# A change to a kernel

A Trainium2 kernel in raw Bass. Each change is traced through the code before it is run; then its result is given, and at the end why.

## The inputs

From the reference program:

~~~python
kernel_name = 'mk_gnn_resnorm_d4_gnn_r32_4e3367'
~~~

The reference program's inputs, by name, type and shape:

~~~text
x: float32 [3125, 128]
src: int32 [103125]
dst: int32 [103125]
edge_attr_32: float32 [103125, 32]
edge_type_50: int32 [103125]
L0_gnn_W: float32 [128, 128]
L0_gnn_att_src: float32 [4, 32]
L0_gnn_att_dst: float32 [4, 32]
L0_gnn_bias: float32 [128]
L0_gnn_bn_gamma: float32 [128]
L0_gnn_bn_beta: float32 [128]
L0_gnn_ln_gamma: float32 [128]
L0_gnn_ln_beta: float32 [128]
L0_gnn_res_W: float32 [128, 128]
L0_gnn_res_b: float32 [128]
L0_gnn_bnres_gamma: float32 [128]
L0_gnn_bnres_beta: float32 [128]
L1_gnn_W: float32 [128, 128]
L1_gnn_b: float32 [128]
L1_gnn_gamma: float32 [128]
L1_gnn_beta: float32 [128]
L2_gnn_bases: float32 [4, 128, 128]
L2_gnn_comps: float32 [50, 4]
L2_gnn_alpha: float32 [50, 1]
L3_gnn_W1: float32 [160, 256]
L3_gnn_b1: float32 [256]
L3_gnn_g1: float32 [256]
L3_gnn_be1: float32 [256]
L3_gnn_W2: float32 [256, 128]
L3_gnn_b2: float32 [128]
L3_gnn_Wu: float32 [256, 128]
L3_gnn_bu: float32 [128]
L3_gnn_gu: float32 [128]
L3_gnn_beu: float32 [128]
~~~

## The kernel

This version passes the check below. Parts that the changes do not touch are left out, as marked.

~~~python
from contextlib import ExitStack
import concourse.bass as bass
from concourse import mybir
F32 = mybir.dt.float32
BF16 = mybir.dt.bfloat16
F16 = mybir.dt.float16
I32 = mybir.dt.int32
ALU = mybir.AluOpType
ACT = mybir.ActivationFunctionType
AX_X = mybir.AxisListType.X
ENG = mybir.EngineType
P = 128
N, E, D = 3125, 103125, 128
HEADS, HC = 4, 32
EDIM, HID = 32, 256
REL, BASES = 50, 4
NT = -(-N // P)
LAST = N - (NT - 1) * P
NPAD = NT * P
PAD_NODE = NPAD - 1
ET = -(-E // P)
SLOTS = ET + NT - 1
SG = -(-SLOTS // P)
SPAD = SG * P
RING = 10
HALF = RING // 2
ITER = SLOTS // RING
assert ITER * RING == SLOTS
GROUP = HALF
GROUPS = SLOTS // GROUP
LONG = 4
LRING = LONG * GROUP
assert GROUPS * GROUP == SLOTS
RING3 = 3 * RING
ITER3 = SLOTS // RING3 - 1
ADD_AHEAD = 22
EDGE_AHEAD = ADD_AHEAD + 2
BATCH3 = RING3 // 2
INV_STEPS, INV_PER_SLOT, INV_SLOTS = 14, 3, 5
POSITIONS = 10
MS = 5
EXT3 = HID + EDIM
EDGE3 = EXT3 + EDIM
ROW3 = EDGE3 + 1
NACC = 5
TRASH = NPAD
ACC_ROWS = NPAD + P
BIG = 1e30
EPS = 1e-5
STAGES = ["slots_made", "base_max", "att_made", "rows_made", "base_scale", "a_zeros", "edge_values",
# ... lines 51 to 53 left out
STAGE = {name: n + 1 for n, name in enumerate(STAGES)}
VECS = ["att_src", "att_dst", "bias", "bn_g", "bn_b", "ln_g", "ln_b", "res_b", "bnres_g", "bnres_b",
        "b_l1", "g_l1", "be_l1", "bu", "gu", "beu"]
def gnn_stack(nc, x, src_t, dst_t, typ_t, attr_t, W0, resW, vec, W1T, bases, comps, alpha, W1x, W1e, b1, g1, be1,
              W2, b2, Wu, out):
    with ExitStack() as ctx:
        def sb(name, shape, dt=F32):
            return ctx.enter_context(nc.sbuf_tensor(name, shape, dt))
        def sem(name):
            return ctx.enter_context(nc.semaphore(name))
        events = {}
        def ev(name):
            if name not in events:
                events[name] = sem(name)
            return events[name]
        h_dram = nc.dram_tensor("h_dram", (NPAD, D), F32, kind="Internal").ap()
        rows_dram = [nc.dram_tensor(f"rows_dram{k}", (SPAD * P,), F16 if k == 2 else BF16, kind="Internal").ap() for k in range(3)]
        g_dram = nc.dram_tensor("g_dram", (P, SLOTS, D), F32, kind="Internal").ap()
        p_dram = nc.dram_tensor("p_dram", (NPAD, ROW3), F32, kind="Internal").ap()
        slot_dram = [nc.dram_tensor(f"slot_dram{k}", (SPAD, 1), I32, kind="Internal").ap() for k in range(3)]
        acc_dram = [nc.dram_tensor(f"acc_dram{k}", (ACC_ROWS, D), F32, kind="Internal").ap() for k in range(NACC)]
        X = sb("X", [P, NT, D])
        H = sb("H", [P, NT, D])
        ACCB = sb("ACCB", [P, NT * HID])
        T12 = sb("T12", [P, SPAD * 8])
# ... lines 79 to 82 left out
        ACC3 = ACCB[:, 0:NT * HID].rearrange("p (t f) -> p t f", f=HID)
        ARENA = sb("ARENA", [P, SPAD * 21])
        def carve(buf, at, *dims):
            n = 1
            for d in dims:
                n *= d
            names = "abcd"[:len(dims)]
            return buf[:, at:at + n].rearrange("p (" + " ".join(names) + ") -> p " + " ".join(names),
                                               **dict(zip(names[1:], dims[1:])))
        AS = carve(ARENA, 0, SPAD, 4)
        ADAS = carve(ARENA, SPAD * 4, SPAD, 8)
        EXF = carve(ARENA, SPAD * 12, SPAD, 9)
        DR, SR, TR, DL, HI, LO, VALID, FIRST = [carve(ARENA, SPAD * (12 + k), SG, P) for k in range(8)]
        RI = T12[:, 0:3 * SPAD].bitcast(I32).rearrange("p (k g l) -> p k g l", k=3, l=P)
        HII = T12[:, 3 * SPAD:4 * SPAD].bitcast(I32).rearrange("p (g l) -> p g l", l=P)
        ROWB = carve(T12[:, SPAD * 5:SPAD * 6].bitcast(BF16), 0, 2, SG, P)
        ROWH = carve(T12[:, SPAD * 6:SPAD * 6 + SPAD // 2].bitcast(F16), 0, SG, P)
        spread = ACCB[:, 0:6 * HALF * P].bitcast(BF16)
        BCAST = carve(spread, 0, 2, 2, HALF * P)
        OTLO = carve(spread, 4 * HALF * P, 2, HALF, P)
        OTDST = carve(spread, 6 * HALF * P, 2, HALF, P)
        HIA = carve(spread, 8 * HALF * P, 2, HALF, NT)
        PICK = carve(ACCB, 6 * HALF * P, HALF, NT, HEADS)
        LOA0 = carve(T12[:, 0:HALF * P].bitcast(BF16), 0, 2, HALF, P)
        HIA0 = carve(T12[:, HALF * P:HALF * P + HALF * NT + 3].bitcast(BF16), 0, 2, HALF, NT)
        VT, AT = carve(T12, 0, SG, HEADS, P), carve(T12, SPAD * 4, SG, HEADS, P)
        FT = carve(ACCB, 0, SG, HEADS, P)
        MT = carve(ACCB, 0, SPAD, HEADS)
        FIRSTC = T12[:, SPAD * 4:SPAD * 5]
        R_FM, R_LM, R_FD, R_LD, R_LINK, R_W = [ARENA[0:HEADS, SPAD * (12 + k):SPAD * (13 + k)] for k in (1, 2, 3, 4, 5, 8)]
        R_CF, R_CB, R_A = [ACCB[0:HEADS, SPAD * (4 + k):SPAD * (5 + k)] for k in range(3)]
        R_OUT = R_LD
        COEF = carve(ARENA, 0, SPAD, BASES)
        YP = [carve(ARENA[:, o:o + NT * 2 * D].bitcast(F16), 0, NT, BASES * D)
              for o in (SPAD * 4, SPAD * 4 + NT * 2 * D)]
        l1r = SPAD * 4
        OHT = carve(ARENA[:, l1r:l1r + RING * 64].bitcast(BF16), 0, 2, HALF, P)
        OTT = carve(ARENA[:, l1r + RING * 64:l1r + RING * 128].bitcast(BF16), 0, 2, HALF, P)
        SRCROWS = carve(ARENA[:, l1r + RING * 128:l1r + RING * 192].bitcast(F16), 0, 2, HALF * P)
        JUNK = carve(ARENA, l1r + RING * 192, 2, P)
        DUP = carve(ARENA, SPAD * 8, SPAD)
        FIRSTSRC = carve(ARENA, SPAD * 9, SPAD)
        l2r = SPAD * 4 + NT * BASES * D
        OH01 = carve(ACCB, 0, RING, P)
        GX = carve(ACCB, RING * P, LRING, P)
        OH2 = carve(ACCB[:, 3 * MS * P:3 * MS * P + MS * P // 2].bitcast(F16), 0, MS, P)
        OT2 = carve(ACCB[:, 4 * MS * P:5 * MS * P].bitcast(F16), 0, MS, 2, P)
        EQ = carve(ACCB, 0, MS, P)
        MSG2 = carve(ACCB, MS * P, 2, MS, P)
        SRCH = ARENA[:, l2r + 8 * P:l2r + 8 * P + SPAD // 2].bitcast(F16)
        assert l2r + 8 * P + SPAD // 2 <= SPAD * 20
        PN = carve(ARENA, 0, NT, ROW3)
        HC3 = carve(ARENA, 0, RING3, ROW3)
        l3r = RING3 * ROW3
        ZB = carve(ARENA, l3r, MS, HID)
        GE = carve(ARENA, l3r + MS * HID, MS, HID)
        l3r += 2 * MS * HID
        AEW = carve(ARENA, l3r, BATCH3, EDIM)
        l3r += BATCH3 * EDIM
        OHX = carve(ARENA, l3r, 2, MS, P)
        assert NT <= RING3 and l3r + 2 * MS * P <= SPAD * 20
        W1XT = carve(T12, NT * D, 2, P)
        B1T = carve(T12, NT * D + 2 * P, 2, P)
        W1ET = carve(T12, NT * D + 4 * P, 2, EDIM)
        DLC = sb("DLC", [P, SPAD], BF16)
        HIC = sb("HIC", [P, SPAD], BF16)
        LOC = sb("LOC", [P, SPAD], BF16)
        SRC = sb("SRC", [P, SPAD])
        SRCI = sb("SRCI", [P, SPAD], I32)
        TYC = sb("TYC", [P, SPAD], BF16)
        SCI = ARENA[:, SPAD * 20:SPAD * 21].bitcast(I32)
        ttab = sb("ttab", [1, 3, SPAD], I32)
        iota = sb("iota", [P, P])
        iotab = sb("iotab", [P, P], BF16)
        pcol = sb("pcol", [P, 1])
# ... lines 158 to 163 left out
        VEC = sb("VEC", [P, len(VECS), D])
# ... lines 165 to 181 left out
        ADN = sb("ADN", [P, NT, 8])
        ADNB = carve(ACCB[:, 5000:5000 + 12 * NT].bitcast(BF16), 0, 3, NT, 8)
        zerob = sb("zerob", [P, 2], BF16)
        SMN = carve(T12, 2 * NT * D, 4, NT, 4)
        EXT = carve(T12, 2 * NT * D + 16 * NT, NT, 2 * HEADS + 1)
        DIS = sb("DIS", [P, 2, NT])
        CNT = sb("CNT", [P, NT])
        HAS = sb("HAS", [P, NT])
        stat = sb("stat", [P, 4, P])
        jcol = sb("jcol", [P, SG])
        slots = sb("slots", [P, 4, SG])
        sloti = sb("sloti", [P, 3, SG], I32)
        jend = carve(T12, SPAD * 5, 2, ET)
        jendi = carve(ACCB[:, 0:2 * ET].bitcast(I32), 0, 2, ET)
        carry = sb("carry", [P, 3, SG, HEADS])
        wsum = sb("wsum", [P, 4])
        scalei = sb("scalei", [1, 1], I32)
        SS = sb("SS", [P, 4, RING3])
        GR = sb("GR", [P, RING, D])
# ... lines 201 to 204 left out
        WIDE = ctx.enter_context(nc.psum_tensor("WIDE", [P, 7 * 512], F32))
        LASTB = ctx.enter_context(nc.psum_tensor("LASTB", [P, 512], F32))
        def bank(b, n=512):
            return LASTB[:, 0:n] if b == 7 else WIDE[:, b * 512:b * 512 + n]
        NODES = WIDE[:, 0:NT * D].rearrange("p (t f) -> p t f", f=D)
        SUMS = WIDE[:, 0:POSITIONS * HID].rearrange("p (t f) -> p t f", f=HID)
        EXTP = WIDE[:, NT * D:NT * (D + 2 * HEADS + 1)].rearrange("p (t f) -> p t f", f=2 * HEADS + 1)
        def V(name):
            return VEC[:, VECS.index(name), :]
        def over_tiles(v):
            return v.unsqueeze(1).broadcast_to([P, NT, v.shape[-1]])
        def over_features(v, n=D):
            return v.unsqueeze(2).broadcast_to([P, v.shape[1], n])
# ... lines 218 to 225 left out
        WLOADS = 14 + len(VECS)
        class Chain:
            def __init__(self, eng, s):
                self.eng, self.s, self.n = eng, s, 0
            def __call__(self, ins):
                ins.then_inc(self.s, 1)
                self.n += 1
                self.eng.wait_ge(self.s, self.n)
        ctx.enter_context(nc.allow_non_contiguous_dma(reason="columns of the slot tables, once"))
        block = ctx.enter_context(nc.Block())
        def steps3(engine, body):
            with engine.Fori(0, ITER3) as i:
                for q in range(RING3):
                    body(i, q)
            for q in range(SLOTS - ITER3 * RING3):
                body(ITER3, q)
        def by_groups(engine, body):
            with engine.Fori(0, GROUPS // LONG) as i:
                for g in range(LONG):
                    body(i, g)
            for g in range(GROUPS % LONG):
                body(GROUPS // LONG, g)
        def laps(q):
            return -(-(SLOTS - q) // LRING)
        def before_l1(q):
            return ITER * 16 if q < RING else 0
# ... lines 252 to 254 left out
        def exists(i, q):
            return not isinstance(i, int) or i * RING3 + q < SLOTS
        def fills3(i, q):
            return i * (RING3 // RING) + (q // RING + 1)
        def tile_registers(engine, i, ahead=0, step=RING, n=RING, row=1):
            return nc.values_load_multi_w_load_instructions(
                ttab[0:1, row, bass.ds(i * step + ahead, n)], engines=[engine], min_val=0,
                max_val=NT - 1 if row == 1 else POSITIONS - 1,
                skip_runtime_bounds_check_because="the slot table is clamped to the node tiles when it is made")[1]
        @block.sync
        def _(sp):
            def store_nodes(table, tile):
                return sp.dma_start(table.rearrange("(t p) f -> p t f", p=P), tile)
            sp.dma_start(jendi[0:1, 0, :], dst_t[:, P - 1:P].rearrange("t a -> a t")).then_inc(ev("ends_loaded"), 16)
            sp.wait_ge(ev("padding_zero"), 1)
# ... lines 270 to 281 left out
            for dst, s in w:
                sp.dma_start(dst, s).then_inc(weights_loaded, 16)
            sp.wait_ge(stage_done, STAGE["slots_made"])
            for k in range(3):
                sp.dma_start(slot_dram[k].rearrange("(g p) a -> p (g a)", p=P), sloti[:, k, :]).then_inc(ev("slots_stored"), 16)
            sp.wait_ge(ev("slots_stored"), 48)
            for k in range(3):
                sp.dma_start(ttab[0:1, k, :], slot_dram[k].rearrange("s a -> a s")).then_inc(ev("slots_loaded"), 16)
            sp.wait_ge(stage_done, STAGE["att_made"])
            store_nodes(h_dram, H[:, :, :]).then_inc(ev("h0_stored"), 16)
            sp.wait_ge(stage_done, STAGE["rows_made"])
            for k, rows in enumerate((ROWB[:, 0], ROWB[:, 1], ROWH)):
                sp.dma_start(rows_dram[k].rearrange("(g p l) -> p g l", p=P, l=P), rows).then_inc(ev("rows_stored"), 16)
            sp.wait_ge(ev("rows_stored"), 48)
# ... lines 296 to 304 left out
            for k in range(NACC):
                sp.dma_start(acc_dram[k].rearrange("(t p) f -> p t f", p=P),
                             carve(T12, 0, NT + 1, D)).then_inc(ev("acc_zero_stored"), 16)
            sp.wait_ge(stage_done, STAGE["l1_ready"])
            with sp.Fori(0, ITER) as i:
# ... lines 310 to 314 left out
            sp.wait_ge(stage_done, STAGE["l2_mixes_done"])
            sp.wait_ge(ev("l2_gathered"), SLOTS + 3 + MS)
            for k, dst in enumerate([T1, T2, ACC1, ACC1B, H[:, :, :]]):
                sp.dma_start(dst, acc_dram[k][0:NPAD, :].rearrange("(t p) f -> p t f", p=P)).then_inc(ev("acc_loaded"), 16)
            sp.wait_ge(stage_done, STAGE["p_made"])
            store_nodes(p_dram, PN).then_inc(ev("p_stored"), 16)
            sp.wait_ge(stage_done, STAGE["l3_ready"])
            edge_tiles = []
            def attr_load(i, q):
                if q % RING == 0:
                    edge_tiles[:] = nc.values_load_multi_w_load_instructions(
                        ttab[0:1, 0, bass.ds(i * RING3 + q, RING)], engines=[ENG.SP], min_val=0, max_val=ET - 1,
                        skip_runtime_bounds_check_because="the slot table is clamped to the edge tiles when it is made")[1]
                tile = bass.ds(edge_tiles[q % RING], 1)
                sp.wait_ge(ev("l3_edge_part"), i * RING3 + q + 1)
                sp.dma_start(A3[0:EDIM, q % RING, :], attr_t[tile, :].rearrange("a (f e) -> (a f) e", f=EDIM)
                             ).then_inc(attr_landed[q % RING], 16)
# ... lines 332 to 337 left out
        def _(pool):
            pool.iota(iota[:, :], pattern=[[1, P]], base=0, channel_multiplier=0,
                      allow_small_or_imprecise_dtypes=True).then_inc(ev("iotas"), 1)
            pool.iota(pcol[:, :], pattern=[[0, 1]], base=0, channel_multiplier=1,
                      allow_small_or_imprecise_dtypes=True).then_inc(ev("iotas"), 1)
            pool.iota(jcol[:, :], pattern=[[P, SG]], base=0, channel_multiplier=1,
                      allow_small_or_imprecise_dtypes=True).then_inc(ev("iotas"), 1)
            pool.iota(jend[0:1, 1, :], pattern=[[1, ET]], base=0, channel_multiplier=0,
                      allow_small_or_imprecise_dtypes=True).then_inc(ev("iotas"), 1)
            pool.wait_ge(stage_done, STAGE["slots_made"])
            for k, table in enumerate((dst_t, src_t, typ_t)):
                for g in range(SG):
                    pool.indirect_dma_start(RI[:, k, g, :], None, table[:, :],
                                            bass.IndirectOffsetOnAxis(ap=sloti[:, 0, g:g + 1], axis=0)
                                            ).then_inc(ev("rows_gathered"), 16)
            def row_of(j):
                return bass.IndirectOffsetOnAxis(ap=SRCI[:, j:j + 1], axis=0)
            pool.wait_ge(ev("column_copied"), 5)
            pool.wait_ge(ev("h0_stored"), 16)
            for j in range(SLOTS):
                q = j % RING
                if j >= RING and j % HALF == 0:
                    pool.wait_ge(ev(f"g_stored{q // HALF}"), j // RING * 16)
                pool.indirect_dma_start(GR[:, q, :], None, h_dram[:, :], row_of(j)).then_inc(landed[q], 16)
            pool.wait_ge(ev("l1_h"), 1)
            pool.memset(T12[:, 0:(NT + 1) * D], 0.0).then_inc(ev("zeros_made"), 1)
            pool.wait_ge(ev("h1_stored"), 16)
            for j in range(SLOTS):
                q = j % LRING
                if j >= LRING and j % GROUP == 0:
                    pool.wait_ge(ev("l1_sums"), (j - LRING) // GROUP + 1 + 2)
                pool.indirect_dma_start(GX[:, q, :], None, h_dram[:, :], row_of(j)).then_inc(l1_landed[q], 16)
            base = before_l2
            pool.wait_ge(ev("acc_zero_stored"), 16 * NACC)
            pool.wait_ge(stage_done, STAGE["scatter_rows_made"])
            for j in range(SLOTS):
                q = j % RING
                pool.wait_ge(ev("l2_sum_copied"), j + 3)
                if j >= NACC:
                    pool.wait_ge(landed[(j - NACC) % RING], base + ((j - NACC) // RING + 1) * 16)
                pool.indirect_dma_start(acc_dram[q % NACC][:, :],
                                        bass.IndirectOffsetOnAxis(ap=SCI[:, j:j + 1], axis=0),
                                        GR[:, q, :], None, compute_op=ALU.add).then_inc(landed[q], 16)
            for q in range(RING):
                pool.wait_ge(landed[q], base + ITER * 16)
            pool.sem_inc(ev("scatters_done"), 1)
            pool.wait_ge(stage_done, STAGE["x3_made"])
            pool.memset(A3, 0.0).then_inc(ev("l3_rings_set"), 1)
            pool.memset(PN[:, :, EXT3:EDGE3], 0.0).then_inc(ev("l3_rings_set"), 1)
            pool.wait_ge(ev("p_stored"), 16)
            base = before_l3
            for j in range(SLOTS):
                if j >= RING:
                    pool.wait_ge(landed[j % RING], base + j // RING * 16)
                if j >= RING3:
                    pool.wait_ge(ev("l3_normed"), j - RING3 + 1)
                pool.indirect_dma_start(HC3[:, j % RING3, :], None, p_dram[:, :],
                                        bass.IndirectOffsetOnAxis(ap=SRCI[:, j:j + 1], axis=0)
                                        ).then_inc(landed[j % RING], 16)
        @block.tensor
        def _(pe):
            def transpose_nodes(tile):
                for t in range(NT):
                    last = pe.transpose(NODES[:, t, :], tile[:, t, :], ident[:, :])
                return last
            def project(tile_t, w):
                for t in range(NT):
                    last = pe.matmul(NODES[:, t, :], tile_t[:, t, :], w, start=True, stop=True)
                return last
            def node_sums(tile, n):
                pe.wait_ge(bn_in, n)
                pe.matmul(bank(7, D), ones[:, 0:1].broadcast_to([P, P]), whole_tiles_sum, start=True, stop=False)
                last = pe.matmul(bank(7, D), ones[0:LAST, 0:1].broadcast_to([LAST, P]), tile[0:LAST, NT - 1, :], start=False, stop=True)
                last.then_inc(bn_sums, 1)
# ... lines 412 to 431 left out
            pe.wait_ge(stage_done, STAGE["base_scale"])
            pe.matmul(bank(7, 2), ones[0:1, 0:1].broadcast_to([1, P]), wsum[0:1, 2:4], start=True, stop=True).then_inc(ev("base_scale_spread"), 1)
            pe.wait_ge(stage_done, STAGE["a_zeros"])
            pe.wait_ge(ev("slots_loaded"), 48)
            with pe.Fori(0, ITER) as i:
                ts = tile_registers(ENG.PE, i)
                for h in range(2):
                    n = i * 2 + h + 1
# ... lines 440 to 482 left out
            def clear_nodes():
                for b in range(7):
                    last = pe.matmul(bank(b), identb[:, :], zerob[:, 0:1].broadcast_to([P, 512]), start=True, stop=False, skip_group_check=True)
                return last
# ... lines 487 to 568 left out
            def turn(j, q):
                pe.wait_ge(ev("l2_onehot"), j + 1)
                pe.wait_ge(ev("l2_turned_copied"), j + 1)
                turned = bank(7, P).bitcast(F16)
                pe.transpose(turned[:, 0:P], OH2[:, q % MS, :], identh[:, :])
                pe.transpose(turned[:, P:2 * P], SRCH[:, bass.ds(j, 1)].broadcast_to([P, P]), identh[:, :]
                             ).then_inc(ev("l2_turned"), 1)
            def gather(j, q, t):
                pe.wait_ge(ev("l2_turned_copied"), j + 2)
                pe.wait_ge(ev("l2_mixed"), j + 1)
                for k, part in enumerate(YP):
                    last = pe.matmul(bank(q % MS), OT2[:, q % MS, 0, :], part[:, bass.ds(t, 1), :].rearrange("p a b -> p (a b)"),
                                     start=(k == 0), stop=(k == 1))
                last.then_inc(ev("l2_gathered"), 1)
# ... lines 583 to 632 left out
            pe.sem_inc(ev("l3_sums"), 2 * MS)
            pe.sem_inc(ev("l3_edge_part"), RING)
            def edge_part(i, q):
                pe.wait_ge(attr_landed[q % RING], fills3(i, q) * 16)
                pe.wait_ge(ev("l3_added"), i * RING3 + q + 1)
                pe.matmul(bank(5 + q % 3, EDGE3), A3[:, q % RING, :], W1es[:, :], start=True, stop=True
                          ).then_inc(ev("l3_edge_part"), 1)
            def sum_step(i, q):
                if q % MS == 0:
                    positions[:] = tile_registers(ENG.PE, i, q, RING3, MS, 2)
                if exists(i, q + EDGE_AHEAD):
                    edge_part(i, q + EDGE_AHEAD)
                j = i * RING3 + q
                if q % MS == 0:
                    pe.wait_ge(ev("l3_onehot"), i * (RING3 // MS) + q // MS + 1)
                pe.wait_ge(ev("l3_gelu"), j + 1 + MS)
                pe.wait_ge(ev("l3_sums_copied"), j + 1)
                pe.matmul(SUMS[:, bass.ds(positions[q % MS], 1), :].rearrange("p a b -> p (a b)"), OHX[:, q // MS % 2, q % MS, :],
                          GE[:, q % MS, :], start=False, stop=False, skip_group_check=True).then_inc(ev("l3_sums"), 1)
            positions = []
            pe.wait_ge(stage_done, STAGE["l3_ready"])
# ... lines 654 to 656 left out
            for q in range(EDGE_AHEAD):
                edge_part(0, q)
            pe.wait_ge(ev("l3_cleared"), 1)
            steps3(pe, sum_step)
            pe.wait_ge(ev("l3_sums_ready"), 1)
            for n, src in enumerate((ACC3[:, :, 0:D], ACC3[:, :, D:2 * D])):
                transpose_nodes(src).then_inc(ev("l3_turned"), 1)
                pe.wait_ge(ev("l3_turned_copied"), n + 1)
# ... lines 665 to 669 left out
        def _(act):
            link = Chain(act, act_step)
            devs = [0]
            def copy(dst, src):
                return act.activation(dst, src, ACT.Copy)
            def deviation(n):
                devs[0] += 1
                act.wait_ge(var_ready, devs[0])
                act.activation(stat[:, 2, 0:n], stat[:, 1, 0:n], ACT.Sqrt).then_inc(dev_ready, 1)
            act.wait_ge(ev("nodes_turned"), 1)
            copy(ACC1B, NODES).then_inc(ev("nodes_turned_copied"), 1)
            for n, (dst, b) in enumerate([(DLC[:, :], 2), (SRC[:, :], 4), (TYC[:, :], 0), (HIC[:, :], 2), (LOC[:, :], 4)]):
                act.wait_ge(ev("column_turned"), n + 1)
                if n == 1:
                    link(copy(SRCI[:, :], WIDE[:, b * 512:b * 512 + SPAD]))
                copy(dst, WIDE[:, b * 512:b * 512 + SPAD]).then_inc(ev("column_copied"), 1)
            act.sem_inc(ev("a_adas_copied"), 2)
            act.wait_ge(ev("rows_stored"), 48)
            act.wait_ge(stage_done, STAGE["a_zeros"])
            def a_rows(i, h):
                act.wait_ge(ev("a_onehot"), i * 2 + h + 1)
                for k in range(2):
                    act.dma_start(BCAST[:, h, k, :], rows_dram[k][bass.ds((i * RING + h * HALF) * P, HALF * P)].partition_broadcast(P)
                                  ).then_inc(ev(f"a_rows_landed{h}"), 16)
            def a_adas(i, h):
                act.wait_ge(ev("a_values"), i * 2 + h + 1)
                copy(ADAS[:, bass.ds(i * RING + h * HALF, HALF), :],
                     bank(2 + h)[:, 0:HALF * 8].rearrange("p (k c) -> p k c", c=8)).then_inc(ev("a_adas_copied"), 1)
# ... lines 698 to 708 left out
            def l0_load(i, g):
                act.wait_ge(ev("l0_sums"), i * LONG + g + 1)
                act.wait_ge(ev(f"g_stored{g % 2}"), (i * (LONG // 2) + g // 2 + 1) * 16)
                act.dma_start(GX[:, g * GROUP:(g + 1) * GROUP, :], g_dram[:, bass.ds(i * LRING + g * GROUP, GROUP), :]
                              ).then_inc(ev(f"l0_loaded{g}"), 16)
# ... lines 714 to 716 left out
            act.wait_ge(ev("nodes_turned"), 2)
            copy(ACC1, NODES).then_inc(ev("nodes_turned_copied"), 1)
            deviation(D)
            deviation(NT)
# ... lines 721 to 723 left out
            act.wait_ge(ev("nodes_turned"), 3)
            copy(T1, NODES).then_inc(ev("nodes_turned_copied"), 1)
            act.sem_inc(ev("l1_coefs_copied"), 1)
            with act.Fori(0, ITER) as i:
# ... lines 728 to 739 left out
            act.wait_ge(ev("nodes_turned"), 4)
            copy(T2, NODES).then_inc(ev("nodes_turned_copied"), 1)
            for t in range(NT):
                act.wait_ge(ev("l2_y"), t + 1)
                copy(YP[0][:, t, :], bank(t % 4)).then_inc(ev("l2_y_high"), 1)
            act.sem_inc(ev("l2_turned_copied"), 1)
            act.sem_inc(ev("l2_sum_copied"), 2)
            def copy_turned(j, q):
                act.wait_ge(ev("l2_turned"), j + 1 + MS)
                act.wait_ge(ev("l2_gathered"), j + 1)
                act.wait_ge(ev("l2_equal"), j + 1)
                copy(OT2[:, q % MS, :, :].rearrange("p a b -> p (a b)"), bank(7, P).bitcast(F16)).then_inc(ev("l2_turned_copied"), 1)
            def mix_first(j, q):
                act.wait_ge(ev("l2_gathered"), j + 1 + MS)
                act.wait_ge(ev("l2_summed"), j + 1)
                for b in (1, 0):
                    last = act.activation(MSG2[:, b, q % MS, :], bank(q % MS)[:, b * D:(b + 1) * D], ACT.Copy,
                                          scale=COEF[:, bass.ds(j, 1), b:b + 1].rearrange("p a b -> p (a b)"))
                last.then_inc(ev("l2_mixed_first"), 1)
# ... lines 759 to 765 left out
            with act.Fori(0, ITER) as i:
                for q in range(RING):
# ... lines 768 to 770 left out
                    act.wait_ge(landed[q], i * 16 + before_l2)
                    copy(GR[:, q, :], bank(5 + q % 2, D)).then_inc(ev("l2_sum_copied"), 1)
                    copy_turned(j + 4, q + 4)
            deviation(NT)
            act.wait_ge(ev("nodes_turned"), 5)
            copy(T1, NODES).then_inc(ev("nodes_turned_copied"), 1)
            act.wait_ge(ev("w1_turned"), 1)
            link(copy(W1XT.rearrange("p k f -> p (k f)"), bank(0, 2 * P)))
            link(copy(B1T.rearrange("p k f -> p (k f)"), bank(1, 2 * P)))
            copy(W1ET.rearrange("p k f -> p (k f)"), bank(2, 2 * EDIM)).then_inc(ev("w1t_copied"), 1)
            for t in range(NT):
                act.wait_ge(ev("l3_p_copied"), t + 1)
# ... lines 783 to 786 left out
            act.wait_ge(ev("w2_turned"), 1)
            copy(W2T.rearrange("p k f -> p (k f)"), WIDE[:, 0:2 * P]).then_inc(ev("w2t_copied"), 1)
            act.wait_ge(ev("w2u"), 1)
            link(copy(W2U.rearrange("p k f -> p (k f)"), WIDE[:, 0:2 * P]))
            copy(B2U[:, :], WIDE[:, 2 * P:3 * P]).then_inc(ev("w2u_copied"), 1)
            act.sem_inc(ev("l3_gelu"), MS)
            act.sem_inc(ev("l3_sums_copied"), 1)
            def gelu(i, q):
                j = i * RING3 + q
                act.wait_ge(ev("l3_normed"), j + 1)
                act.wait_ge(ev("l3_sums"), j + 1 + MS)
                act.activation(GE[:, q % MS, :], ZB[:, q % MS, :], ACT.Gelu).then_inc(ev("l3_gelu"), 1)
            def copy_sums(i, q):
                if q % MS == 0:
                    places[:] = [tile_registers(ENG.Activation, i, q, RING3, MS, row) for row in (1, 2)]
                act.wait_ge(ev("l3_sums"), i * RING3 + q + 1 + 2 * MS)
                copy(ACC3[:, bass.ds(places[0][q % MS], 1), :].rearrange("p a b -> p (a b)"),
                     SUMS[:, bass.ds(places[1][q % MS], 1), :].rearrange("p a b -> p (a b)")).then_inc(ev("l3_sums_copied"), 1)
            def gelu_step(i, q):
                if exists(i, q + 2):
                    gelu(i, q + 2)
                copy_sums(i, q)
            places = []
            act.wait_ge(stage_done, STAGE["l3_ready"])
            act.wait_ge(ev("slots_loaded"), 48)
            for q in range(2):
                gelu(0, q)
            steps3(act, gelu_step)
            for n, dst in enumerate((T1, T2)):
                act.wait_ge(ev("l3_turned"), n + 1)
                copy(dst, NODES).then_inc(ev("l3_turned_copied"), 1)
            deviation(NT)
            act.wait_ge(stage_done, STAGE["u_normed"])
# ... lines 820 to 822 left out
        def _(v):
            link = Chain(v, dve_step)
            devs, bns, stages = [0], [0], []
            def made(name):
                assert name == STAGES[len(stages)]
                stages.append(name)
                v.sem_inc(stage_done, 1)
            def tt(out, a, b, op):
                return v.tensor_tensor(out, a, b, op)
            def ts1(out, a, s, op, s2=None, op2=None):
                if op2 is None:
                    return v.tensor_scalar(out, a, s, None, op)
                return v.tensor_scalar(out, a, s, s2, op, op2)
            def inverse_deviation(n):
                devs[0] += 1
                v.wait_ge(dev_ready, devs[0])
                link(v.reciprocal(stat[:, 3, 0:n], stat[:, 2, 0:n]))
            def layer_norm(dst, src):
# ... lines 841 to 851 left out
                link(last)
            def affine(tile, gain, shift):
                link(tt(tile, tile, over_tiles(gain), ALU.mult))
                link(tt(tile, tile, over_tiles(shift), ALU.add))
            def batch_norm(tile, squares, gain, shift):
                link(v.tensor_reduce(whole_tiles_sum, tile[:, 0:NT - 1, :].rearrange("p t f -> p f t"), AX_X, ALU.add))
                v.sem_inc(bn_in, 1)
# ... lines 859 to 872 left out
            def leaky(out, z):
                return v.scalar_tensor_tensor(out=out, in0=z, scalar=0.2, in1=z, op0=ALU.mult, op1=ALU.max)
# ... lines 875 to 890 left out
            for g in range(SG):
                link(v.tensor_scalar(T12[:, 0:ET], WIDE[:, 0:ET], jcol[:, g:g + 1], 0.0, ALU.is_lt, ALU.add,
                                     accum_out=slots[:, 0, g:g + 1]))
            link(ts1(slots[:, 0, :], slots[:, 0, :], float(ET - 1), ALU.min))
            link(tt(slots[:, 1, :], jcol[:, :], slots[:, 0, :], ALU.subtract))
            link(ts1(slots[:, 1, :], slots[:, 1, :], float(NT - 1), ALU.min))
            link(ts1(slots[:, 2, :], slots[:, 1, :], -float(P), ALU.mult))
            link(ts1(slots[:, 3, :], slots[:, 1, :], float(POSITIONS), ALU.is_ge, -float(POSITIONS), ALU.mult))
            link(tt(slots[:, 3, :], slots[:, 3, :], slots[:, 1, :], ALU.add))
            link(ts1(T12[:, 0:SG], slots[:, 1, :], float(2 * POSITIONS), ALU.is_ge, -float(POSITIONS), ALU.mult))
            link(tt(slots[:, 3, :], slots[:, 3, :], T12[:, 0:SG], ALU.add))
            link(v.tensor_copy(sloti[:, 0:2, :], slots[:, 0:2, :]))
            link(v.tensor_copy(sloti[:, 2, :], slots[:, 3, :]))
            made("slots_made")
            v.wait_ge(weights_loaded, 16 * WLOADS)
            link(ts1(coef[:, 0:BASES], coef[:, 0:BASES], coef[:, BASES:BASES + 1], ALU.mult))
            flat_bases = bas[:, :, :].rearrange("p b f -> p (b f)")
            link(v.tensor_reduce(wsum[:, 0:1], flat_bases, AX_X, ALU.max))
# ... lines 909 to 916 left out
            made("att_made")
            v.wait_ge(ev("rows_gathered"), 16 * 3 * SG)
            link(v.tensor_copy(DR, RI[:, 0]))
            link(v.tensor_copy(SR, RI[:, 1]))
# ... lines 921 to 961 left out
            def a_onehot(i, h):
                n = i * 2 + h + 1
                v.wait_ge(ev(f"a_rows_landed{h}"), i * 32 + 32)
                v.wait_ge(ev("a_picked"), n)
                ts1(OTDST[:, h, :, :].rearrange("p k e -> p (k e)"), BCAST[:, h, 0, :], pcol[:, 0:1], ALU.is_equal)
                ts1(OTLO[:, h, :, :].rearrange("p k e -> p (k e)"), BCAST[:, h, 1, :], pcol[:, 0:1], ALU.is_equal)
                tt(HIA[:, h, :, :], iotab[:, 0:NT].unsqueeze(1).broadcast_to([P, HALF, NT]),
                   HIC[:, bass.ds(i * RING + h * HALF, HALF)].unsqueeze(2).broadcast_to([P, HALF, NT]),
                   ALU.is_equal).then_inc(ev("a_onehot"), 1)
            def a_pick(i, h):
                v.wait_ge(ev("a_values"), i * 2 + h + 1)
                tt(PICK, bank(h)[:, 0:HALF * NT * HEADS].rearrange("p (k t c) -> p k t c", k=HALF, c=HEADS),
                   HIA[:, h, :, :].unsqueeze(3).broadcast_to([P, HALF, NT, HEADS]), ALU.mult).then_inc(ev("a_masked"), 1)
                v.wait_ge(ev("a_masked"), i * 2 + h + 1)
                v.tensor_reduce(AS[:, bass.ds(i * RING + h * HALF, HALF), :], PICK.rearrange("p k t c -> p k c t"),
                                AX_X, ALU.add).then_inc(ev("a_picked"), 1)
# ... lines 978 to 1078 left out
            EXL = SMN[:, 1, :, :]
# ... lines 1080 to 1123 left out
            def l1_types(at, h, n):
                v.wait_ge(ev("l1_types_turned"), n)
                for k in range(HALF):
                    last = ts1(OHT[:, h, k, 0:REL], iotab[:, 0:REL], TYC[:, bass.ds(at + k, 1)], ALU.is_equal)
                last.then_inc(ev("l1_type_onehot"), 1)
            def l1_onehot(i, h):
                v.wait_ge(ev("l1_sums"), i * 2 + h + 1)
                tt(OH01[:, h * HALF:(h + 1) * HALF, :], iota[:, :].unsqueeze(1).broadcast_to([P, HALF, P]),
                   DLC[:, bass.ds(i * RING + h * HALF, HALF)].unsqueeze(2).broadcast_to([P, HALF, P]),
                   ALU.is_equal).then_inc(ev("l1_onehot"), 1)
            l1_types(0, 0, 1)
            with v.Fori(0, ITER) as i:
                for q in range(RING):
# ... lines 1137 to 1145 left out
                    if q % HALF == 1:
                        h = 1 - q // HALF
                        l1_types(i * RING + (q // HALF + 1) * HALF, h, i * 2 + q // HALF + 2)
            v.wait_ge(ev("l1_repeats"), SLOTS + 2 * HALF)
            link(ts1(FIRSTSRC, DUP, 0.5, ALU.is_lt))
            link(v.scalar_tensor_tensor(out=FIRSTSRC, in0=SRC[:, :], scalar=trashcol[:, 1:2], in1=FIRSTSRC,
# ... lines 1152 to 1177 left out
            def onehot(j, q):
                v.wait_ge(ev("l2_turned"), j + 1)
                ts1(OH2[:, q % MS, :], iotab[:, :], DLC[:, bass.ds(j, 1)], ALU.is_equal).then_inc(ev("l2_onehot"), 1)
            def equal(j, q):
                v.wait_ge(ev("l2_turned_copied"), j + 2)
                v.wait_ge(ev("l2_summed"), j + 1)
                ts1(EQ[:, q % MS, :], OT2[:, q % MS, 1, :], SRC[:, bass.ds(j, 1)], ALU.is_equal).then_inc(ev("l2_equal"), 1)
            for j in range(5):
                onehot(j, j)
            for j in range(2):
                equal(j, j)
            with v.Fori(0, ITER) as i:
                for q in range(RING):
                    j = i * RING + q
                    def mix(b):
                        v.scalar_tensor_tensor(out=MSG2[:, 0, q % MS, :], in0=bank(q % MS)[:, b * D:(b + 1) * D],
                                               scalar=COEF[:, bass.ds(j, 1), b:b + 1].rearrange("p a b -> p (a b)"),
                                               in1=MSG2[:, 0, q % MS, :], op0=ALU.mult, op1=ALU.add
                                               ).then_inc(ev("l2_mixed" if b == BASES - 1 else "l2_mixing"), 1)
# ... lines 1197 to 1201 left out
                    mix(3)
            v.wait_ge(ev("l2_equal"), SLOTS + 2 + MS)
            v.wait_ge(ev("l2_turned_copied"), SLOTS + 5)
            made("l2_mixes_done")
            v.wait_ge(ev("acc_loaded"), 16 * NACC)
# ... lines 1207 to 1238 left out
            def add_edge_part(i, q):
                c = q % RING3
                v.wait_ge(ev("l3_edge_part"), i * RING3 + q + 1 + RING)
                v.wait_ge(landed[q % RING], fills3(i, q) * 16 + before_l3)
                tt(HC3[:, c, 0:EDGE3], HC3[:, c, 0:EDGE3], bank(5 + q % 3, EDGE3), ALU.add).then_inc(ev("l3_added"), 1)
# ... lines 1244 to 1269 left out
            def norm(i, q):
                j = i * RING3 + q
                c = q % RING3
                if q % BATCH3 == 0:
                    v.wait_ge(ev("l3_inverse"), (i * 2 + q // BATCH3 + 1) * INV_STEPS)
                v.wait_ge(ev("l3_gelu"), j + 1)
                v.scalar_tensor_tensor(out=ZB[:, q % MS, :], in0=HC3[:, c, 0:HID], scalar=SS[:, 3, c:c + 1], in1=BE1[:, :],
                                       op0=ALU.mult, op1=ALU.add).then_inc(ev("l3_normed"), 1)
            def onehots(i, q):
                g = i * (RING3 // MS) + q // MS
                v.wait_ge(ev("l3_sums"), g * MS + MS)
                tt(OHX[:, q // MS % 2, :, :], iota[:, :].unsqueeze(1).broadcast_to([P, MS, P]),
                   DLC[:, bass.ds(i * RING3 + q, MS)].unsqueeze(2).broadcast_to([P, MS, P]), ALU.is_equal).then_inc(ev("l3_onehot"), 1)
            def slot_step(i, q):
                first = (q + 2 + INV_SLOTS) // BATCH3 * BATCH3
# ... lines 1285 to 1304 left out
            for q in range(2):
                norm(0, q)
            steps3(v, slot_step)
            v.wait_ge(ev("l3_sums_copied"), SLOTS + 1)
            for lo, hi in ((2 * POSITIONS, NT), (POSITIONS, 2 * POSITIONS)):
                link(tt(ACC3[:, lo:hi, :], ACC3[:, lo:hi, :], ACC3[:, lo - POSITIONS:hi - POSITIONS, :], ALU.subtract))
            v.sem_inc(ev("l3_sums_ready"), 1)
            for t in range(NT):
# ... lines 1313 to 1324 left out
def kernel(**inputs):
# ... lines 1326 to 1330 left out
    def feed(name, a):
        a = np.ascontiguousarray(a)
        arrays[name] = a
        return nc.dram_tensor(name, a.shape, mybir.dt.from_np(a.dtype), kind="ExternalInput").ap()
    def tiles_of_edges(a, pad):
        whole = np.full((ET * P,) + a.shape[1:], pad, a.dtype)
        whole[:E] = a
        return whole.reshape((ET, P) + a.shape[1:])
# ... lines 1339 to 1365 left out
    out = nc.dram_tensor("out_0", (N, D), F32, kind="ExternalOutput").ap()
# ... lines 1367 to 1370 left out
~~~

## The check

Each version is built for the chip and then run in the instruction-level simulator with its race detector on. The run must end, and the outputs must be finite and agree with the reference within bounds. A version can fail by a data race, a semaphore race, a deadlock, NaN or inf, wrong values, a read of memory that it has not written, or a refusal by the build. The simulator fills memory that was never written with NaN and refuses most reads of bytes that still belong to an earlier tile.

## Change 1, to the kernel above

~~~diff
--- before.py
+++ after.py
@@ -37,7 +37,8 @@
 EDGE_AHEAD = ADD_AHEAD + 2
 BATCH3 = RING3 // 2
 INV_STEPS, INV_PER_SLOT, INV_SLOTS = 14, 3, 5
-POSITIONS = 10
+BANKS3 = 5
+POSITIONS = 2 * BANKS3
 MS = 5
 EXT3 = HID + EDIM
 EDGE3 = EXT3 + EDIM
@@ -70,7 +71,7 @@
         rows_dram = [nc.dram_tensor(f"rows_dram{k}", (SPAD * P,), F16 if k == 2 else BF16, kind="Internal").ap() for k in range(3)]
         g_dram = nc.dram_tensor("g_dram", (P, SLOTS, D), F32, kind="Internal").ap()
         p_dram = nc.dram_tensor("p_dram", (NPAD, ROW3), F32, kind="Internal").ap()
-        slot_dram = [nc.dram_tensor(f"slot_dram{k}", (SPAD, 1), I32, kind="Internal").ap() for k in range(3)]
+        slot_dram = [nc.dram_tensor(f"slot_dram{k}", (SPAD, 1), I32, kind="Internal").ap() for k in range(5)]
         acc_dram = [nc.dram_tensor(f"acc_dram{k}", (ACC_ROWS, D), F32, kind="Internal").ap() for k in range(NACC)]
         X = sb("X", [P, NT, D])
         H = sb("H", [P, NT, D])
@@ -141,6 +142,7 @@
         l3r += BATCH3 * EDIM
         OHX = carve(ARENA, l3r, 2, MS, P)
         assert NT <= RING3 and l3r + 2 * MS * P <= SPAD * 20
+        places = T12[0:1, 0:3 * SPAD].bitcast(I32).rearrange("p (k s) -> p k s", k=3)
         W1XT = carve(T12, NT * D, 2, P)
         B1T = carve(T12, NT * D + 2 * P, 2, P)
         W1ET = carve(T12, NT * D + 4 * P, 2, EDIM)
@@ -151,7 +153,7 @@
         SRCI = sb("SRCI", [P, SPAD], I32)
         TYC = sb("TYC", [P, SPAD], BF16)
         SCI = ARENA[:, SPAD * 20:SPAD * 21].bitcast(I32)
-        ttab = sb("ttab", [1, 3, SPAD], I32)
+        ttab = sb("ttab", [1, 2, SPAD], I32)
         iota = sb("iota", [P, P])
         iotab = sb("iotab", [P, P], BF16)
         pcol = sb("pcol", [P, 1])
@@ -189,8 +191,8 @@
         HAS = sb("HAS", [P, NT])
         stat = sb("stat", [P, 4, P])
         jcol = sb("jcol", [P, SG])
-        slots = sb("slots", [P, 4, SG])
-        sloti = sb("sloti", [P, 3, SG], I32)
+        slots = sb("slots", [P, 6, SG])
+        sloti = sb("sloti", [P, 5, SG], I32)
         jend = carve(T12, SPAD * 5, 2, ET)
         jendi = carve(ACCB[:, 0:2 * ET].bitcast(I32), 0, 2, ET)
         carry = sb("carry", [P, 3, SG, HEADS])
@@ -256,10 +258,14 @@
             return not isinstance(i, int) or i * RING3 + q < SLOTS
         def fills3(i, q):
             return i * (RING3 // RING) + (q // RING + 1)
-        def tile_registers(engine, i, ahead=0, step=RING, n=RING, row=1):
+        def place_registers(engine, i, q, row):
             return nc.values_load_multi_w_load_instructions(
-                ttab[0:1, row, bass.ds(i * step + ahead, n)], engines=[engine], min_val=0,
+                places[0:1, row, bass.ds(i * RING3 + q, MS)], engines=[engine], min_val=0,
                 max_val=NT - 1 if row == 1 else POSITIONS - 1,
+                skip_runtime_bounds_check_because="the slot table is clamped to the node tiles when it is made")[1]
+        def tile_registers(engine, i, ahead=0, step=RING, n=RING):
+            return nc.values_load_multi_w_load_instructions(
+                ttab[0:1, 1, bass.ds(i * step + ahead, n)], engines=[engine], min_val=0, max_val=NT - 1,
                 skip_runtime_bounds_check_because="the slot table is clamped to the node tiles when it is made")[1]
         @block.sync
         def _(sp):
@@ -282,13 +288,16 @@
             for dst, s in w:
                 sp.dma_start(dst, s).then_inc(weights_loaded, 16)
             sp.wait_ge(stage_done, STAGE["slots_made"])
-            for k in range(3):
+            for k in range(2):
                 sp.dma_start(slot_dram[k].rearrange("(g p) a -> p (g a)", p=P), sloti[:, k, :]).then_inc(ev("slots_stored"), 16)
-            sp.wait_ge(ev("slots_stored"), 48)
-            for k in range(3):
+            sp.wait_ge(ev("slots_stored"), 32)
+            for k in range(2):
                 sp.dma_start(ttab[0:1, k, :], slot_dram[k].rearrange("s a -> a s")).then_inc(ev("slots_loaded"), 16)
             sp.wait_ge(stage_done, STAGE["att_made"])
             store_nodes(h_dram, H[:, :, :]).then_inc(ev("h0_stored"), 16)
+            for k in range(2, 5):
+                sp.dma_start(slot_dram[k].rearrange("(g p) a -> p (g a)", p=P), sloti[:, k, :]).then_inc(ev("slots_stored"), 16)
+            sp.wait_ge(ev("slots_stored"), 80)
             sp.wait_ge(stage_done, STAGE["rows_made"])
             for k, rows in enumerate((ROWB[:, 0], ROWB[:, 1], ROWH)):
                 sp.dma_start(rows_dram[k].rearrange("(g p l) -> p g l", p=P, l=P), rows).then_inc(ev("rows_stored"), 16)
@@ -319,6 +328,8 @@
             sp.wait_ge(stage_done, STAGE["p_made"])
             store_nodes(p_dram, PN).then_inc(ev("p_stored"), 16)
             sp.wait_ge(stage_done, STAGE["l3_ready"])
+            for k in range(3):
+                sp.dma_start(places[0:1, k, :], slot_dram[2 + k].rearrange("s a -> a s")).then_inc(ev("places_loaded"), 16)
             edge_tiles = []
             def attr_load(i, q):
                 if q % RING == 0:
@@ -432,7 +443,7 @@
             pe.wait_ge(stage_done, STAGE["base_scale"])
             pe.matmul(bank(7, 2), ones[0:1, 0:1].broadcast_to([1, P]), wsum[0:1, 2:4], start=True, stop=True).then_inc(ev("base_scale_spread"), 1)
             pe.wait_ge(stage_done, STAGE["a_zeros"])
-            pe.wait_ge(ev("slots_loaded"), 48)
+            pe.wait_ge(ev("slots_loaded"), 32)
             with pe.Fori(0, ITER) as i:
                 ts = tile_registers(ENG.PE, i)
                 for h in range(2):
@@ -639,7 +650,7 @@
                           ).then_inc(ev("l3_edge_part"), 1)
             def sum_step(i, q):
                 if q % MS == 0:
-                    positions[:] = tile_registers(ENG.PE, i, q, RING3, MS, 2)
+                    positions[:] = place_registers(ENG.PE, i, q, 0)
                 if exists(i, q + EDGE_AHEAD):
                     edge_part(i, q + EDGE_AHEAD)
                 j = i * RING3 + q
@@ -657,6 +668,7 @@
             for q in range(EDGE_AHEAD):
                 edge_part(0, q)
             pe.wait_ge(ev("l3_cleared"), 1)
+            pe.wait_ge(ev("places_loaded"), 48)
             steps3(pe, sum_step)
             pe.wait_ge(ev("l3_sums_ready"), 1)
             for n, src in enumerate((ACC3[:, :, 0:D], ACC3[:, :, D:2 * D])):
@@ -790,7 +802,7 @@
             link(copy(W2U.rearrange("p k f -> p (k f)"), WIDE[:, 0:2 * P]))
             copy(B2U[:, :], WIDE[:, 2 * P:3 * P]).then_inc(ev("w2u_copied"), 1)
             act.sem_inc(ev("l3_gelu"), MS)
-            act.sem_inc(ev("l3_sums_copied"), 1)
+            act.sem_inc(ev("l3_sums_copied"), BANKS3 - 1)
             def gelu(i, q):
                 j = i * RING3 + q
                 act.wait_ge(ev("l3_normed"), j + 1)
@@ -798,20 +810,24 @@
                 act.activation(GE[:, q % MS, :], ZB[:, q % MS, :], ACT.Gelu).then_inc(ev("l3_gelu"), 1)
             def copy_sums(i, q):
                 if q % MS == 0:
-                    places[:] = [tile_registers(ENG.Activation, i, q, RING3, MS, row) for row in (1, 2)]
-                act.wait_ge(ev("l3_sums"), i * RING3 + q + 1 + 2 * MS)
-                copy(ACC3[:, bass.ds(places[0][q % MS], 1), :].rearrange("p a b -> p (a b)"),
-                     SUMS[:, bass.ds(places[1][q % MS], 1), :].rearrange("p a b -> p (a b)")).then_inc(ev("l3_sums_copied"), 1)
+                    whence[:] = [place_registers(ENG.Activation, i, q, row) for row in (1, 2)]
+                act.wait_ge(ev("l3_sums"), i * RING3 + q + 2 * MS)
+                act.wait_ge(ev("l3_sums_copied"), i * RING3 + q + BANKS3 - 1)
+                copy(ACC3[:, bass.ds(whence[0][q % MS], 1), :].rearrange("p a b -> p (a b)"),
+                     SUMS[:, bass.ds(whence[1][q % MS], 1), :].rearrange("p a b -> p (a b)")).then_inc(ev("l3_sums_copied"), 1)
             def gelu_step(i, q):
                 if exists(i, q + 2):
                     gelu(i, q + 2)
                 copy_sums(i, q)
-            places = []
+            whence = []
             act.wait_ge(stage_done, STAGE["l3_ready"])
-            act.wait_ge(ev("slots_loaded"), 48)
+            act.wait_ge(ev("places_loaded"), 48)
             for q in range(2):
                 gelu(0, q)
             steps3(act, gelu_step)
+            act.wait_ge(ev("l3_sums"), SLOTS + 2 * MS)
+            act.wait_ge(ev("l3_sums_copied"), SLOTS + BANKS3 - 1)
+            copy(ACC3[:, NT - 1, :], SUMS[:, (NT - 1) % BANKS3 * 2 + (NT - 1) // BANKS3 % 2, :]).then_inc(ev("l3_sums_copied"), 1)
             for n, dst in enumerate((T1, T2)):
                 act.wait_ge(ev("l3_turned"), n + 1)
                 copy(dst, NODES).then_inc(ev("l3_turned_copied"), 1)
@@ -895,13 +911,25 @@
             link(tt(slots[:, 1, :], jcol[:, :], slots[:, 0, :], ALU.subtract))
             link(ts1(slots[:, 1, :], slots[:, 1, :], float(NT - 1), ALU.min))
             link(ts1(slots[:, 2, :], slots[:, 1, :], -float(P), ALU.mult))
-            link(ts1(slots[:, 3, :], slots[:, 1, :], float(POSITIONS), ALU.is_ge, -float(POSITIONS), ALU.mult))
-            link(tt(slots[:, 3, :], slots[:, 3, :], slots[:, 1, :], ALU.add))
-            link(ts1(T12[:, 0:SG], slots[:, 1, :], float(2 * POSITIONS), ALU.is_ge, -float(POSITIONS), ALU.mult))
-            link(tt(slots[:, 3, :], slots[:, 3, :], T12[:, 0:SG], ALU.add))
             link(v.tensor_copy(sloti[:, 0:2, :], slots[:, 0:2, :]))
-            link(v.tensor_copy(sloti[:, 2, :], slots[:, 3, :]))
             made("slots_made")
+            link(ts1(slots[:, 4, :], slots[:, 1, :], 0.0, ALU.is_equal, float(NT), ALU.mult))
+            link(v.scalar_tensor_tensor(out=slots[:, 4, :], in0=slots[:, 1, :], scalar=-1.0, in1=slots[:, 4, :],
+                                        op0=ALU.add, op1=ALU.add))
+            for tile, place in ((1, 3), (4, 5)):
+                fives = stat[:, 0, 0:SG]
+                link(ts1(fives, slots[:, tile, :], float(BANKS3), ALU.is_ge))
+                for n in range(2, NT // BANKS3):
+                    link(v.scalar_tensor_tensor(out=fives, in0=slots[:, tile, :], scalar=float(n * BANKS3), in1=fives,
+                                                op0=ALU.is_ge, op1=ALU.add))
+                link(v.scalar_tensor_tensor(out=slots[:, place, :], in0=fives, scalar=-float(BANKS3), in1=slots[:, tile, :],
+                                            op0=ALU.mult, op1=ALU.add))
+                link(v.scalar_tensor_tensor(out=slots[:, place, :], in0=slots[:, place, :], scalar=2.0, in1=fives,
+                                            op0=ALU.mult, op1=ALU.add))
+                for n in (2, 4):
+                    link(ts1(stat[:, 1, 0:SG], fives, float(n), ALU.is_ge, -2.0, ALU.mult))
+                    link(tt(slots[:, place, :], slots[:, place, :], stat[:, 1, 0:SG], ALU.add))
+            link(v.tensor_copy(sloti[:, 2:5, :], slots[:, 3:6, :]))
             v.wait_ge(weights_loaded, 16 * WLOADS)
             link(ts1(coef[:, 0:BASES], coef[:, 0:BASES], coef[:, BASES:BASES + 1], ALU.mult))
             flat_bases = bas[:, :, :].rearrange("p b f -> p (b f)")
@@ -1305,7 +1333,7 @@
             for q in range(2):
                 norm(0, q)
             steps3(v, slot_step)
-            v.wait_ge(ev("l3_sums_copied"), SLOTS + 1)
+            v.wait_ge(ev("l3_sums_copied"), SLOTS + BANKS3)
             for lo, hi in ((2 * POSITIONS, NT), (POSITIONS, 2 * POSITIONS)):
                 link(tt(ACC3[:, lo:hi, :], ACC3[:, lo:hi, :], ACC3[:, lo - POSITIONS:hi - POSITIONS, :], ALU.subtract))
             v.sem_inc(ev("l3_sums_ready"), 1)
~~~

### Trace

1. The diff, hunk by hunk.
- `BANKS3 = 5`, `POSITIONS = 2 * BANKS3`: the value is still 10.
- `slot_dram`: 3 to 5 tables. `ttab`: 3 to 2 rows. `slots` gains 2 rows (4 to 6), as does `sloti` (3 to 5).
- `places`: new int32 view of `T12[0:1, 0:3 * SPAD]`.
- `place_registers`: loads from `places`. `tile_registers` keeps row 1 of `ttab`.
- SP: two tables go to `ttab` (`slots_loaded` 32), three more are stored after `att_made` (`slots_stored` 80), and `places` is loaded after `l3_ready` (`places_loaded` 48).
- PE: waits 32, uses row 0, and gains a wait on `places_loaded`.
- ACT: `l3_sums_copied` starts at 4, `copy_sums` uses rows 1 and 2, and one last copy is added.
- DVE: new place arithmetic in `slots` and `stat`, and the final wait is `SLOTS + BANKS3`.

2. Constants. NT = 25, ET = 806, SLOTS = 830, SG = 7, SPAD = 896, RING3 = 30 and ITER3 = 26. The tail therefore runs q = 0..49 from slot 780. The last register load covers 825..829, inside 896. SBUF shrinks: `ttab` loses 3584 bytes per partition, while `slots` and `sloti` gain 56 each.

3. Place arithmetic. `range(2, NT // BANKS3)` is 2, 3, 4, so `fives` sums tests against 5, 10, 15 and 20, which is floor(t/5) in 0..4. Then `place = t - 5*fives`, doubled, plus `fives`, minus 2 for each of `fives >= 2` and `fives >= 4`. For t = 0, 7, 13, 24 this gives 0, 5, 6, 8, equal to 2*(t%5) + (t//5)%2.
Row 4 is (t - 1) + 25*(t == 0): 24 for t = 0, otherwise t - 1. `sloti[:, 2:5, :]` thus holds place(t), previous tile, and its place. Rows 0, 1, 2 of `places` match the calls: PE uses 0, ACT uses `(1, 2)`, and the maxima 9, 24, 9 hold. Every step goes through `link`, so same-engine read-after-write is waited on. In-place operands coincide exactly.

4. Does the scratch in `stat` or `sloti` collide? `deviation` on ACT reads `stat[:, 1]` only after `var_ready`, which comes from a later DVE normalisation. After `slots_made`, SP reads `sloti` rows 0 and 1 and Pool reads row 0, while DVE writes rows 2..4: disjoint bytes. T12 is no longer scratch in this calculation, so Pool's gathers into `RI` are not disturbed by it.

5. Transport. `sp.wait_ge(stage_done, STAGE["att_made"])` precedes the three new stores, and DVE reaches `made("att_made")` after the linked `tensor_copy` into `sloti[:, 2:5, :]`. `slots_stored` counts 2*16 = 32, then 32 + 48 = 80. The later three are issued only after 32 is waited on, so that wait cannot be met by other increments. `sp.wait_ge(ev("slots_stored"), 80)` comes before the reads of `slot_dram[2 + k]`. The Trainium skill's DMA page says that only the full increment shows landed data; each of these waits is the full sum. `slots_loaded` now ends at 32, and the printed PE wait is lowered accordingly. The ACT wait becomes `places_loaded` 48, which is 3*16.

6. Who else owns `T12[0:1, 0:2688]` from `l3_ready` on? `W1XT` starts at NT*D = 3200, beyond 2688. The allocations of `T1`, `W2T` and `A3` are left out, so their exact bytes cannot be checked. If T1 begins at 0, its transposed nodes serve the P projection, and `l3_p_copied` and `p_made` precede `l3_ready`. At the end ACT writes `T1` only after `l3_turned`; PE increments that after all its register loads, and ACT's own loads come earlier in its program. No printed access overlaps in time.

7. Does `copy_sums` copy finished sums? Node tile = j - e with e rising by at most one per slot, so the tile rises 0..24 by at most one per slot and visits each. At slot j with tile t the copy takes tile t-1 and waits `l3_sums >= j + 10`, i.e. 10 initial plus sums 0..j-1. All slots of t-1 are among those. Place(t-1) is next used by t+9, far later. Tiles 0..23 are thus copied once complete. Tile 24 is copied last from `SUMS` index 4*2 + 0 = 8 after `SLOTS + 2 * MS`. The classes are still t mod 10, so the two subtractions fit.

8. Bank conflicts. Position p lies in bank p//2 = t%5. PE's sum j waits `l3_sums_copied >= j + 1`; from an initial 4 this means copies 0..j-4 are done. Copy j' starts after sums 0..j'-1. So copy j' may overlap only sums j'..j'+3, whose tiles lie in t..t+3. The copy reads bank (t-1)%5; the differences 1..4 are never 0 modulo 5. For example, at slot 4 PE waits for 5, which is copy 0. Different banks run clean according to the Trainium skill's PSUM page. `edge_part` uses banks 5..7.

9. First copy: j = 0 waits only for 10, which `pe.sem_inc(ev("l3_sums"), 2 * MS)` already supplies. Could it read bank 4 (place 8) before the clear? The three lines after PE's `l3_ready` wait are left out, but `l3_cleared` is waited on just after the edge parts. ACT runs `gelu(0, 0)` first, needing `l3_normed`; `norm(0, 0)` needs `l3_inverse`, which depends on edge sums added after `edge_part` matmuls. If PE clears ahead of those, its matmuls complete in program order per the skill, so the clear is complete. A DVE clear ahead of `norm` would be ordered through `l3_normed` too. The read gives zero, written into `ACC3[:, 24, :]` and replaced at the end. The location of the clear remains an inference.

10. Writes to ACC3. Repeated copies overwrite the same tile. `act.wait_ge(ev("l3_sums_copied"), i * RING3 + q + BANKS3 - 1)` requires 4 + j, i.e. copy j-1 complete. The last copy waits 834 and raises the count to 835 = `SLOTS + BANKS3`, the DVE wait. One engine increments this semaphore, serially.

11. Deadlock? At step j ACT does gelu j+2 (needs sums through j-3), then copy j (sums through j-1). Sum j-1 needs gelu j-1 and copies through j-5, all earlier on ACT. In the loop, both changed cross-engine waits are looser than before. SP issues the `places` loads before the attribute loads, so neither PE nor ACT blocks them. No cycle forms.

12. Forecast. The riskiest new access is ACT reading SUMS while PE accumulates. `pe.wait_ge(ev("l3_sums_copied"), j + 1)` with initial 4 bounds it to four distinct other banks. What remains open is the unseen owners of T12 and the placing of the clear. No printed line gives a fault, so a pass is expected.

Verdict before the run: it passes the check (chance of passing: 88 in 100).

### Result

The version passed the check. It also gave the right result on a Trainium2 chip.

## Why change 1 passed

A near version failed with a data race:

~~~text
PsumBankConflict: PSUM bank conflict (core 0): Activation READ(WIDE) and the earlier PE WRITE(WIDE) both use PSUM bank 0, partitions 0-31, and nothing orders them: the earlier instruction is PE instruction #18011 and engine Activation is only synchronized with PE instructions through #18007.
Prior Instruction I-17766 :  PE Matmult out=[dt.float32@WIDE_set:R[PE_tmp_17764][[3584, 128], [1, 256]]] in=[dt.float32@ARENA_set+10910:[[18816, 128], [1, 256]], dt.float32@ARENA_set+13310:[[18816, 128], [1, 128]]] start_tensor_calc=False stop_tensor_calc=False tile_size=(128, 128) tile_position=(0, 0)  update:S[l3_sums]++1
[cut]
~~~

From that version to this one (the hunks that bear on the fault; 4 others are left out):

~~~diff
--- before.py
+++ after.py
@@ -38,5 +38,6 @@
 BATCH3 = RING3 // 2
 INV_STEPS, INV_PER_SLOT, INV_SLOTS = 14, 3, 5
-POSITIONS = 10
+BANKS3 = 5
+POSITIONS = 2 * BANKS3
 MS = 5
 EXT3 = HID + EDIM
@@ -799,5 +803,5 @@
             copy(B2U[:, :], WIDE[:, 2 * P:3 * P]).then_inc(ev("w2u_copied"), 1)
             act.sem_inc(ev("l3_gelu"), MS)
-            act.sem_inc(ev("l3_sums_copied"), POSITIONS - 1)
+            act.sem_inc(ev("l3_sums_copied"), BANKS3 - 1)
             def gelu(i, q):
                 j = i * RING3 + q
@@ -908,15 +912,23 @@
             link(ts1(slots[:, 1, :], slots[:, 1, :], float(NT - 1), ALU.min))
             link(ts1(slots[:, 2, :], slots[:, 1, :], -float(P), ALU.mult))
-            link(ts1(slots[:, 3, :], slots[:, 1, :], float(POSITIONS), ALU.is_ge, -float(POSITIONS), ALU.mult))
-            link(tt(slots[:, 3, :], slots[:, 3, :], slots[:, 1, :], ALU.add))
-            link(ts1(T12[:, 0:SG], slots[:, 1, :], float(2 * POSITIONS), ALU.is_ge, -float(POSITIONS), ALU.mult))
-            link(tt(slots[:, 3, :], slots[:, 3, :], T12[:, 0:SG], ALU.add))
             link(v.tensor_copy(sloti[:, 0:2, :], slots[:, 0:2, :]))
-            for k, of, n in ((4, 1, NT), (5, 3, POSITIONS)):
-                link(ts1(slots[:, k, :], slots[:, of, :], 0.0, ALU.is_equal, float(n), ALU.mult))
-                link(v.scalar_tensor_tensor(out=slots[:, k, :], in0=slots[:, of, :], scalar=-1.0, in1=slots[:, k, :],
-                                            op0=ALU.add, op1=ALU.add))
+            made("slots_made")
+            link(ts1(slots[:, 4, :], slots[:, 1, :], 0.0, ALU.is_equal, float(NT), ALU.mult))
+            link(v.scalar_tensor_tensor(out=slots[:, 4, :], in0=slots[:, 1, :], scalar=-1.0, in1=slots[:, 4, :],
+                                        op0=ALU.add, op1=ALU.add))
+            for tile, place in ((1, 3), (4, 5)):
+                fives = stat[:, 0, 0:SG]
+                link(ts1(fives, slots[:, tile, :], float(BANKS3), ALU.is_ge))
+                for n in range(2, NT // BANKS3):
+                    link(v.scalar_tensor_tensor(out=fives, in0=slots[:, tile, :], scalar=float(n * BANKS3), in1=fives,
+                                                op0=ALU.is_ge, op1=ALU.add))
+                link(v.scalar_tensor_tensor(out=slots[:, place, :], in0=fives, scalar=-float(BANKS3), in1=slots[:, tile, :],
+                                            op0=ALU.mult, op1=ALU.add))
+                link(v.scalar_tensor_tensor(out=slots[:, place, :], in0=slots[:, place, :], scalar=2.0, in1=fives,
+                                            op0=ALU.mult, op1=ALU.add))
+                for n in (2, 4):
+                    link(ts1(stat[:, 1, 0:SG], fives, float(n), ALU.is_ge, -2.0, ALU.mult))
+                    link(tt(slots[:, place, :], slots[:, place, :], stat[:, 1, 0:SG], ALU.add))
             link(v.tensor_copy(sloti[:, 2:5, :], slots[:, 3:6, :]))
-            made("slots_made")
             v.wait_ge(weights_loaded, 16 * WLOADS)
             link(ts1(coef[:, 0:BASES], coef[:, 0:BASES], coef[:, BASES:BASES + 1], ALU.mult))
~~~

The easiest place to break was ACT's copy of one SUMS tile while PE adds into another. `copy_sums` at slot j reads the previous tile, t-1, after sums 0..j-1, so sum j may already be running. The start value `act.sem_inc(ev("l3_sums_copied"), BANKS3 - 1)` and PE's wait for j + 1 let PE run only until sum j+3 while copy j is pending. Those sums touch tiles t..t+3 at most. Place 2*(t%5) + (t//5)%2 puts tile t in bank t%5, so the copied tile's bank differs by 1 to 4 modulo 5.

The near version used place t mod 10, two consecutive tiles to a bank, and started the semaphore at `POSITIONS - 1`, which is 9. By that wait alone PE could then reach sum j+8, though each sum also waits for `l3_gelu`, and ACT issues gelu j+3 only after copy j. Sum j alone suffices: tiles 0 and 1 were both in bank 0. The message reports an ACT read and a PE write in bank 0, unordered. The likely case is a copy of an even tile beside sums into the next one, but the exact pair is not named. The deciding rule, in the message and the skill's PSUM page, is that order is owed per bank and quadrant, even for different columns. The original kernel was safe because, starting at 1, its copies and sums alternated.

The trace in hindsight. The forecast was right, and step 8 decided it: from a start of 4, copy j overlaps at most sums j..j+3, in four other banks. Step 3's places 0, 5, 6, 8 for tiles 0, 7, 13, 24 recount correctly, as do 834 and 835 in step 10. Steps 6 and 9 rested on left-out lines, the owners of T12 and the place of the clear; the pass settles both doubts for the simulator's race detector, and the right result on the chip agrees. Step 7's one-tile-per-slot rise follows from the slot count, partly through left-out lines. The near version's race is the hazard that step 8 tested. Whether it would collide on a chip is not run; the skill's PSUM page says such accesses raise an error.

To carry over. When a semaphore's start value is raised so that PE may run ahead of a PSUM copy, list the tiles PE can reach while the copy is pending and check that their banks, not just their columns, differ from the copied one.
